# A change to a kernel

A Trainium2 kernel in raw Bass. Each change is traced through the code before it is run; then its result is given, and at the end why.

## The inputs

From the reference program:

~~~python
kernel_name = 'mk_sandwich_d1_jaxref_r8_0d89ff'
~~~

The reference program's inputs, by name, type and shape:

~~~text
L0_attn_x: float32 [16, 256, 128]
L0_attn_w_qkv: float32 [128, 384]
L0_attn_w_out: float32 [128, 128]
L0_attn_b_out: float32 [128]
L0_ffn_ln1_w: float32 [2, 128]
L0_ffn_ln1_b: float32 [2, 128]
L0_ffn_ln2_w: float32 [2, 128]
L0_ffn_ln2_b: float32 [2, 128]
L0_ffn_wq: float32 [2, 128, 128]
L0_ffn_wk: float32 [2, 128, 128]
L0_ffn_wv: float32 [2, 128, 128]
L0_ffn_wo: float32 [2, 128, 128]
L0_ffn_bq: float32 [2, 128]
L0_ffn_bk: float32 [2, 128]
L0_ffn_bv: float32 [2, 128]
L0_ffn_bo: float32 [2, 128]
L0_ffn_gate_w: float32 [2, 128, 8]
L0_ffn_gate_b: float32 [2, 8]
L0_ffn_e_w1: float32 [2, 8, 128, 512]
L0_ffn_e_b1: float32 [2, 8, 512]
L0_ffn_e_w2: float32 [2, 8, 512, 128]
L0_ffn_e_b2: float32 [2, 8, 128]
~~~

## The kernel

This version passes the check below. Parts that the changes do not touch are left out, as marked.

~~~python
from contextlib import ExitStack
import numpy as np
import concourse.bass as bass
from concourse import mybir
ALU = mybir.AluOpType
ACT = mybir.ActivationFunctionType
AX = mybir.AxisListType
F32 = mybir.dt.float32
BF16 = mybir.dt.bfloat16
I32 = mybir.dt.int32
U32 = mybir.dt.uint32
P = 128
H = 16
HD = P // H
HG = 4
NG = H // HG
E = 8
TOP = 2
EPS = 1e-5
SCALE = float(HD) ** -0.5
MASKED = -1e30
TERM = [(0, 0), (0, 1), (0, 2), (1, 0), (1, 1), (2, 0)]
TERMS = len(TERM)
ROWS = TERMS * HD
SHIFT = P - 2
NPRE, NRSTD, NRES, NSPLIT = 4, 4, 14, 3
STACK_DMAS = TERMS
NTOP, NPLACE = 6, 7
def need(eng, sem, value):
    if isinstance(value, int) and value <= 0:
        return
    eng.wait_ge(sem, value)
def build(nc, x_in, w_qk, w_v, w_o, b_qk, b_v, b_o, ln1, ln2, gate_w, gate_b, e_w1, e_b1, e_w2, e_b2, out):
    B, T, D = x_in.shape
    assert D == P and T == 2 * P and B % 2 == 0 and B >= 10
    L, _, _, DFF = e_w1.shape
    FC = DFF // P
    NT = B * 2
    MAXJ = B
    JOBS = TOP * B + E
    REG = (MAXJ + 1) * T
    pe, act, dve, pool, sp = nc.tensor, nc.scalar, nc.vector, nc.gpsimd, nc.sync
    with ExitStack() as ctx:
        def sb(name, shape, dt=F32):
            return ctx.enter_context(nc.sbuf_tensor(name, shape, dt))
        def sem(name):
            return ctx.enter_context(nc.semaphore(name))
        bank = [ctx.enter_context(nc.psum_tensor(f"bank{i}", [P, 512], F32)) for i in range(8)]
# ... lines 49 to 51 left out
        rank_bank, sum_bank = post_bank[:, T + 4 * E:T + 6 * E], post_bank[:, T + 6 * E:T + 7 * E]
        x_all = sb("x_all", [P, NT, P])
        f_all = sb("f_all", [P, NT, P])
        hT_all = sb("hT_all", [P, NT * P])
# ... lines 56 to 73 left out
        iota_e = sb("iota_e", [P, E])
        pre_st = sb("pre_st", [P, 2, 6])
        pre_mv = sb("pre_mv", [P, 2, 2, 2])
        pre_r = sb("pre_r", [P, 2, 2])
# ... lines 78 to 96 left out
        post_r = sb("post_r", [P, 2, 2])
        st2 = sb("st2", [P, 2, 6])
        mv2 = sb("mv2", [P, 2, 2, 2])
        r2 = sb("r2", [P, 2, 2])
# ... lines 101 to 113 left out
        before = sb("before", [P, P], BF16)
# ... lines 115 to 145 left out
        x_routed = nc.dram_tensor("x_routed", [E * REG + T, P], F32, kind="Internal").ap()
        y_routed = nc.dram_tensor("y_routed", [JOBS * T, P], F32, kind="Internal").ap()
# ... lines 148 to 151 left out
        expert_ld = [sem("expert_ld0"), sem("expert_ld1")]
        pre_stats, pre_rstd, xn_ok = sem("pre_stats"), sem("pre_rstd"), sem("xn_ok")
        xT_ps, xT_sb, qk_ps, v_ps = sem("xT_ps"), sem("xT_sb"), sem("qk_ps"), sem("v_ps")
        qkf_sb, split, v_sb = sem("qkf_sb"), sem("split"), sem("v_sb")
# ... lines 156 to 160 left out
        o1_ps, attn_n, o2_ps, onT_sb, o3_ps = sem("o1_ps"), sem("attn_n"), sem("o2_ps"), sem("onT_sb"), sem("o3_ps")
        res, post_rstd = sem("res"), sem("post_rstd")
        hT_ps, hT_sb, lg_ps, lg_sb = sem("hT_ps"), sem("hT_sb"), sem("lg_ps"), sem("lg_sb")
        gate_v, gate_a, gate_p = sem("gate_v"), sem("gate_a"), sem("gate_p")
# ... lines 165 to 176 left out
        SMALL = 12 * 16
# ... lines 178 to 180 left out
            def __init__(self, v, par, phase):
                self.v, self.par, self.phase = v, par, phase
                self.b = v - phase * B
        def item(step, d):
            n, par, phase, lo, hi = step
            if isinstance(n, int):
                v = n + d
                return Item(v, v % 2, v // B) if lo <= v < hi else None
            return Item(n + d, (par + d) % 2, phase)
        def step_phase(step):
            n, par, phase, lo, hi = step
            return 2 if lo == 2 * B else 1
        def group(step, k, lag):
            d, g = divmod(k - lag, NG)
            return item(step, d), g
        def run_steps(eng, slot, lo, hi):
            def peeled(a, b):
                for n in range(a, b):
                    for k in range(NG):
                        slot((n, n % 2, None, lo, hi), k)
            at = lo - (3 if hi == 3 * B else 2)
            for phase in range(lo // B, hi // B):
                first, last = phase * B + (6 if phase == 1 else 4), phase * B + B - (4 if phase == 2 else 2)
                peeled(at, first)
                with eng.Fori(first, last - 1, 2) as n:
                    for d in range(2):
                        for k in range(NG):
# ... lines 208 to 210 left out
        def alone(eng):
            eng.sem_inc(waited, 1)
        def unit(i, g, u):
            return 12 * i.v + 3 * g + u + 1
        def stack_ready(i):
            return 8 * STACK_DMAS * (i.v + (2 if i.par == 0 else 1))
        def rows_ready(i, g):
            return 32 * i.v + 16 * (g // 2 + 1)
# ... lines 219 to 257 left out
        def pe_values(i, g, half):
            G = 4 * i.v + g
# ... lines 260 to 272 left out
        def pe_max_T(i, g):
            G = 4 * i.v + g
            pe.wait_ge(negmax, 2 * G + 2)
            need(pe, mT_sb, G)
            o = mid_bank[0:2 * HG, 0:P].bitcast(BF16)
            for qb in range(2):
                m = nc.tensor.transpose(o[:, qb * P:(qb + 1) * P],
                                        mparts[:, g % 2, qb].rearrange("p a h -> p (a h)"), identb[:])
            m.then_inc(maxT_ps, 1)
        def pe_xT(i):
            pe.wait_ge(xn_ok, 2 * i.v + 2)
            need(pe, qkf_sb, 4 * i.v)
            for j in range(2):
                m = nc.tensor.transpose(pre_bank[:, j * P:(j + 1) * P], xn[:, i.par, j], ident[:])
            m.then_inc(xT_ps, 1)
        def pe_qk(i):
            pe.wait_ge(xT_sb, i.v + 1)
            if i.v - 4 >= B if isinstance(i.v, int) else i.phase > 0:
                pe.wait_ge(hT_sb, i.v - 4 - B + 1)
            for t in range(2):
                m = nc.tensor.matmul(pre_bank[:, t * T:(t + 1) * T], wqk_s[:, i.phase, t], xT[:, i.par],
                                     start=True, stop=True)
            m.then_inc(qk_ps, 1)
        def pe_v(i):
            for j in range(2):
                m = nc.tensor.matmul(v_bank[:, j * P:(j + 1) * P], xT[:, i.par, j * P:(j + 1) * P],
                                     wv_s[:, i.phase], start=True, stop=True)
            m.then_inc(v_ps, 1)
        def pe_o1(i, qb):
            if qb == 0:
                pe.wait_ge(ot_sb, 4 * i.v + 4)
                need(pe, res, NRES * (i.v - 1) + 1)
            else:
                pe.wait_ge(attn_n, 4 * i.v + 2)
            for g in range(NG):
                m = nc.tensor.transpose(post_bank[:, g * P:(g + 1) * P], oT[:, i.par, g, qb * P:(qb + 1) * P],
                                        ident[:])
            m.then_inc(o1_ps, 1)
        def pe_o2(i):
            pe.wait_ge(attn_n, 4 * i.v + 4)
            for qb in range(2):
                m = nc.tensor.transpose(post_bank[:, qb * P:(qb + 1) * P], on[:, i.par, qb], ident[:])
            m.then_inc(o2_ps, 1)
        def pe_o3(i):
            pe.wait_ge(onT_sb, i.v + 1)
            for qb in range(2):
                m = nc.tensor.matmul(post_bank[:, qb * P:(qb + 1) * P], onT[:, i.par, qb * P:(qb + 1) * P],
                                     wo_s[:, i.phase], start=True, stop=True)
            m.then_inc(o3_ps, 1)
        def pe_hT(i):
            pe.wait_ge(res, NRES * i.v + NRES)
            end = (2 if i.v < 2 * B else 3) * B if isinstance(i.v, int) else None
            pe.wait_ge(qkf_sb, 4 * (min(i.v + 4, end) if end else i.v + 4))
            for j in range(2):
                m = nc.tensor.transpose(pre_bank[:, T + j * P:T + (j + 1) * P], hn[:, i.par, j], ident[:])
            m.then_inc(hT_ps, 1)
        def pe_logits(i):
            pe.wait_ge(hT_sb, i.v - B + 1)
            need(pe, lg_sb, i.v - B)
            for j in range(2):
                m = nc.tensor.matmul(lg_bank[:, j * E:(j + 1) * E], hT[:, i.par, j * P:(j + 1) * P],
                                     gw_s[:, 0], start=True, stop=True)
            m.then_inc(lg_ps, 1)
        def pe_rank(i):
            u = i.v - B
            pe.wait_ge(placed, NPLACE * u + 2)
            a = either[:].rearrange("p t e -> p (t e)")
            nc.tensor.matmul(rank_bank, before[:], a, start=True, stop=False, skip_group_check=True)
            nc.tensor.matmul(rank_bank[:, E:2 * E], onesb[:], either[:, 0], start=False, stop=True,
                             skip_group_check=True)
            nc.tensor.matmul(sum_bank, onesb[:], either[:, 0], start=True, stop=False, skip_group_check=True)
            nc.tensor.matmul(sum_bank, onesb[:], either[:, 1], start=False, stop=True,
                             skip_group_check=True).then_inc(rank_ps, 1)
        def pe_slot(step, k):
            first = item(step, -4)
            cur, nxt, nxt2, old, older, oldest = (item(step, d) for d in (0, 1, 2, -1, -2, -3))
            (ie, ge), (iv, gv), (im, gm) = group(step, k, 2), group(step, k, 3), group(step, k, 1)
            if cur:
                pe_max(cur, k, 0)
            if ie:
                pe_scores(ie, ge, 0)
            if k == 0 and nxt:
                pe_qk(nxt)
            if k == 3 and old:
                if nxt:
                    pe.wait_ge(v_sb, nxt.v + 1)
                if oldest and oldest.phase == 1:
                    pe.wait_ge(lg_sb, oldest.v - B + 1)
                if first and first.phase == 1:
                    pe.wait_ge(placed, NPLACE * (first.v - B) + 4)
                pe_o1(old, 0)
            if im:
                pe_max_T(im, gm)
            if cur:
                pe_max(cur, k, 1)
            if ie:
                pe_scores(ie, ge, 1)
# ... lines 370 to 373 left out
            if k == 3 and older and older.phase > 0:
                pe_hT(older)
            if cur:
                pe_max(cur, k, 2)
            if ie:
                pe_scores(ie, ge, 2)
            if iv:
                pe_values(iv, gv, 1)
            if k == 0 and older:
                pe_o3(older)
            if k == 1 and older and (nxt or oldest and oldest.phase == 1):
                pe.wait_ge(res, NRES * older.v + 1)
            if k == 1 and oldest and oldest.phase == 1:
                pe_logits(oldest)
            if k == 1 and first and first.phase == 1:
                pe_rank(first)
            if k == 1 and nxt:
                pe_v(nxt)
            if k == 3 and older and older.phase > 0 and nxt2:
                pe.wait_ge(hT_sb, older.v - B + 1)
            if k == 3 and nxt2:
                pe_xT(nxt2)
            if k == 3 and old:
                pe_o1(old, 1)
        def act_exp(i, g, u):
            act.wait_ge(sT_ps, unit(i, g, u))
            if u == 0:
                need(act, pv_ps, 4 * i.v + g - 1)
            bk = exp_bank[(g + u) % 2]
            if u == 0:
                o, s = prob1[:, g % 2].rearrange("p h q -> p (h q)"), bk[:]
            else:
                o, s = prob0[:, g % 2, 2 * u - 2:2 * u].rearrange("p h q -> p (h q)"), bk[:]
            nc.scalar.activation(o, s, ACT.Exp, scale=SCALE).then_inc(exp_done, 1)
        def act_oT(i, g):
            act.wait_ge(pv_ps, 4 * i.v + g + 1)
            if g == 0:
                need(act, o1_ps, 2 * (i.v - 2) + 2)
            nc.scalar.copy(oT[:, i.par, g], pv_bank[:, 0:T]).then_inc(ot_sb, 1)
        def act_qk(i, t):
            if t == 0:
                act.wait_ge(qk_ps, i.v + 1)
                need(act, split, NSPLIT * (i.v - 1) + 1)
                need(act, stack_dma[i.par], stack_ready(i) - 16 * STACK_DMAS)
            for o in (qkf[:, t], parts[:, i.par, t, 0]):
                nc.scalar.activation(o, pre_bank[:, t * T:(t + 1) * T], ACT.Identity,
                                     bias=bqk_s[:, i.phase, t:t + 1]).then_inc(qkf_sb, 1)
        def act_part(i):
            act.wait_ge(split, NSPLIT * i.v + 1)
            nc.scalar.copy(parts[:, i.par, :, 1], rest[:]).then_inc(split, 1)
        def act_slot(step, k):
            cur, nxt, nxt2, old, older = (item(step, d) for d in (0, 1, 2, -1, -2))
            (ie, ge), (io, go) = group(step, k, 2), group(step, k, 4)
            if io:
# ... lines 428 to 452 left out
            if k == 0 and nxt:
                act_qk(nxt, 1)
            if k == 3 and nxt2:
                act.wait_ge(xT_ps, nxt2.v + 1)
                need(act, v_ps, nxt2.v - 1)
                nc.scalar.activation(xT[:, nxt2.par], pre_bank[:, 0:T], ACT.Identity,
                                     scale=ln1_s[:, nxt2.phase, 0:1], bias=ln1_s[:, nxt2.phase, 1:2])\
                  .then_inc(xT_sb, 1)
        def dve_reduce(i, g, u):
            dve.wait_ge(max_ps, unit(i, g, u))
            if u == 0:
                need(dve, negmax, 2 * (4 * i.v + g) - 2)
            bk = max_bank[(g + u) % 2]
            if u == 0:
                o, s = negm[:, g % 2, 0], bk[:].rearrange("p (h k) -> p h k", h=HG)
            else:
                o, s = negm[:, g % 2, 1, 2 * u - 2:2 * u], bk[:].rearrange("p (h k) -> p h k", h=2)
            nc.vector.tensor_reduce(o, s, AX.X, ALU.max, negate=True).then_inc(max_done, 1)
        def dve_split_max(i, g):
            G = 4 * i.v + g
            dve.wait_ge(max_done, unit(i, g, 2))
            need(dve, maxT_ps, G - 1)
            nc.vector.tensor_copy(mparts[:, g % 2, :, 0], negm[:, g % 2]).then_inc(negmax, 1)
            dve.wait_ge(negmax, 2 * G + 1)
            nc.vector.tensor_tensor(mparts[:, g % 2, :, 1], negm[:, g % 2], mparts[:, g % 2, :, 0],
                                    ALU.subtract).then_inc(negmax, 1)
        def dve_mT(i, g):
            dve.wait_ge(maxT_ps, 4 * i.v + g + 1)
            need(dve, row_dma[g % 2], rows_ready(i, g) - 16)
            nc.vector.tensor_copy(mT[:, g % 2], mid_bank[0:2 * HG, 0:P].bitcast(BF16)).then_inc(mT_sb, 1)
        def dve_norm(i, qb):
            dve.wait_ge(o1_ps, 2 * i.v + qb + 1)
            o = post_bank[:].rearrange("p (h c) -> p h c", c=32)
            need(dve, o2_ps, i.v - 1)
            nc.vector.reciprocal(rden[:, qb], o[:, :, HD]).then_inc(attn_n, 1)
            dve.wait_ge(attn_n, 4 * i.v + 2 * qb + 1)
            nc.vector.tensor_tensor(on[:, i.par, qb].rearrange("p (h d) -> p h d", d=HD), o[:, :, 0:HD],
                                    rden[:, qb].unsqueeze(2).to_broadcast([P, H, HD]),
                                    ALU.mult).then_inc(attn_n, 1)
        def dve_stats(src, st, s, base):
            need(dve, s, base)
            alone(dve)
            for j in range(2):
                nc.vector.bn_stats(st[:, j], src[j]).then_inc(s, 1)
        def dve_moments(st, mv, s, base):
            dve.wait_ge(s, base + 2)
            alone(dve)
            for j in range(2):
                nc.vector.bn_aggr(mv[:, j], st[:, j]).then_inc(s, 1)
        def tiles(t, i):
            return [t[:, bass.ds(2 * i.b + j, 1), :].rearrange("p a d -> p (a d)") for j in range(2)]
        def pair(t, i):
            return t[:, bass.ds(2 * i.b, 2), :]
        def dve_normal(dst, src, mv, r, s, last=1):
            for j in range(2):
                nc.vector.tensor_scalar(dst[j], src[j], mv[:, j, 0:1], r[:, j:j + 1],
                                        ALU.subtract, ALU.mult).then_inc(s, last if j else 1)
        def dve_residual(i):
            base = NRES * i.v
            dve.wait_ge(o3_ps, i.v + 1)
            nc.vector.tensor_tensor(att[:, i.par], post_bank[:, 0:T].rearrange("p (j d) -> p j d", j=2),
                                    bo_s[:, i.phase:i.phase + 1].to_broadcast([P, 2, P]),
                                    ALU.add).then_inc(res, 1)
            if i.phase > 0:
                dve.wait_ge(res, base + 1)
                nc.vector.tensor_tensor(pair(f_all, i), pair(f_all, i), att[:, i.par], ALU.add).then_inc(res, 1)
        def summed(i):
            return NRES * i.v + (2 if i.phase > 0 else 1)
        def dve_residual_stats(i):
            src = tiles(f_all, i) if i.phase > 0 else [att[:, i.par, j] for j in range(2)]
            dve_stats(src, post_st, res, summed(i))
        def dve_residual_moments(i):
            need(dve, post_rstd, NRSTD * (i.v - 2) + 2)
            dve_moments(post_st, post_mv[:, i.par], res, summed(i))
        def dve_normalise(i):
            dve.wait_ge(post_rstd, NRSTD * i.v + (2 if i.phase == 0 else NRSTD))
            if i.phase > 0:
                need(dve, hT_ps, i.v - B - 1)
                if i.phase == 1:
                    need(dve, hk_sb, i.v - B - 1)
                dve_normal([hn[:, i.par, j] for j in range(2)], tiles(f_all, i), post_mv[:, i.par],
                           post_r[:, i.par], res, NRES - 7)
            else:
                att_j = [att[:, i.par, j] for j in range(2)]
                dve_normal(att_j, att_j, post_mv[:, i.par], post_r[:, i.par], res)
        def dve_x(i):
            dve.wait_ge(res, NRES * i.v + 7)
            nc.vector.tensor_tensor(pair(x_all, i), pair(x_all, i), att[:, i.par], ALU.add).then_inc(res, 1)
        def dve_f(i):
            dve.wait_ge(post_rstd, NRSTD * i.v + NRSTD)
            dve_normal(tiles(f_all, i), tiles(x_all, i), mv2[:, i.par], r2[:, i.par], res)
        def dve_values(i):
            dve.wait_ge(v_ps, i.v + 1)
            need(dve, pv_ps, 4 * (i.v - 2) + 4)
            for j in range(2):
                m = nc.vector.tensor_tensor(vaug[:, i.par, j, :, 0:HD],
                                            v_bank[:, j * P:(j + 1) * P].rearrange("p (h d) -> p h d", h=H),
                                            bv_s[:, i.phase].rearrange("p (h d) -> p h d", h=H), ALU.add)
            m.then_inc(v_sb, 1)
        def dve_logits(i):
            dve.wait_ge(lg_ps, i.v - B + 1)
            need(dve, top, NTOP * (i.v - B))
            nc.vector.tensor_tensor(lgt[:], lg_bank.rearrange("p (j e) -> p j e", j=2),
                                    gb_s[:, 0:1].to_broadcast([P, 2, E]), ALU.add).then_inc(lg_sb, 1)
        def dve_top(i, piece):
            u = i.v - B
            at = NTOP * u
            if piece == 0:
                dve.wait_ge(lg_sb, u + 1)
                need(dve, top, at)
                alone(dve)
                for j in range(2):
                    nc.vector.max(out=mx[:, j], in_=lgt[:, j]).then_inc(top, 1)
            elif piece == 1:
                dve.wait_ge(top, at + 2)
                alone(dve)
                for j in range(2):
                    nc.vector.max_index(out=mi[:, j], in_max=mx[:, j], in_values=lgt[:, j]).then_inc(top, 1)
                gap = gap_all[:, bass.ds(2 * i.b, 2)]
                nc.vector.tensor_tensor(gap, mx[:, :, 1], mx[:, :, 0], ALU.subtract).then_inc(top, 1)
            else:
                dve.wait_ge(top, at + 4)
                alone(dve)
                nc.vector.tensor_copy(expert_all[:, bass.ds(2 * i.b, 2)], mi[:, :, 0:TOP]).then_inc(top, 1)
        def dve_place(i, piece):
            u = i.v - B
            at = NPLACE * u
            expert = expert_all[:, bass.ds(2 * i.b, 2)]
            place = place_all[:, bass.ds(2 * i.b, 2)]
            if piece == 0:
                dve.wait_ge(top, NTOP * u + NTOP)
                need(dve, placed, at)
                alone(dve)
                nc.vector.tensor_tensor(onehot[:].rearrange("p t r e -> p (t r) e"),
                                        expert.rearrange("p t r -> p (t r)").unsqueeze(2)
                                        .to_broadcast([P, 2 * TOP, E]),
                                        iota_e[:].unsqueeze(1).to_broadcast([P, 2 * TOP, E]),
                                        ALU.is_equal).then_inc(placed, 1)
            elif piece == 1:
                dve.wait_ge(placed, at + 1)
                need(dve, rank_ps, u)
                nc.vector.tensor_tensor(either[:], onehot[:, :, 0], onehot[:, :, 1], ALU.add).then_inc(placed, 1)
            elif piece == 2:
                dve.wait_ge(rank_ps, u + 1)
                nc.vector.tensor_tensor(places[:], rank_bank.rearrange("p (t e) -> p t e", t=2),
                                        counts[:].unsqueeze(1).to_broadcast([P, 2, E]), ALU.add)\
                  .then_inc(placed, 1)
                dve.wait_ge(placed, at + 3)
                nc.vector.tensor_tensor(counts[:], sum_bank, counts[:], ALU.add).then_inc(placed, 1)
            elif piece == 3:
                dve.wait_ge(placed, at + 4)
                for t in range(2):
                    m = nc.vector.tensor_tensor(picked[:, t], onehot[:, t],
                                                places[:, t:t + 1].to_broadcast([P, TOP, E]), ALU.mult)
                m.then_inc(placed, 1)
            elif piece == 4:
                dve.wait_ge(placed, at + 5)
                nc.vector.tensor_reduce(place, picked[:], AX.X, ALU.add).then_inc(placed, 1)
            else:
                dve.wait_ge(placed, at + 6)
                need(dve, x_sent[i.par], sent(i) - 16 * 2 * TOP)
                nc.vector.scalar_tensor_tensor(out=x_at[:, i.par], in0=expert, scalar=float(REG), in1=place,
                                               op0=ALU.mult, op1=ALU.add).then_inc(placed, 1)
        def sent(i):
            return 8 * 2 * TOP * (i.v - B + (2 if i.par == 0 else 1))
        def dve_combine(i, rank):
            u = i.v - 2 * B
            if rank == 0:
                dve.wait_ge(y_fetch[i.par], fetched(i))
            else:
                dve.wait_ge(combined, 4 * u + 2)
            for t, f in enumerate(tiles(f_all, i)):
                nc.vector.scalar_tensor_tensor(out=f, in0=y_got[:, i.par, t, rank],
                                               scalar=weight_all[:, bass.ds(2 * i.b + t, 1), rank], in1=f,
                                               op0=ALU.mult, op1=ALU.add).then_inc(combined, 1)
        def fetched(i):
            return 8 * 2 * TOP * (i.v - 2 * B + (2 if i.par == 0 else 1))
        def dve_mean(i):
            dve.wait_ge(hT_sb, i.v - B + 1)
            nc.vector.tensor_reduce(hmean[:, bass.ds(i.b, 1)], hT_all[:, bass.ds(i.b * T, T)], AX.X,
                                    ALU.add).then_inc(lg_sb, 1)
        def dve_input(i):
            if i.phase == 0:
                dve.wait_ge(*((x_first, 16) if isinstance(i.v, int) and i.v < 4 else (x_rest, 16)))
            elif i.phase == 1:
                dve.wait_ge(res, NRES * (i.v - B) + NRES)
            else:
                dve.wait_ge(combined, 4 * (i.v - 2 * B) + 4)
            return tiles(x_all if i.phase == 0 else f_all, i)
        def dve_slot(step, k):
            cur, nxt, nxt2, old, older, oldest, first = (item(step, d) for d in (0, 1, 2, -1, -2, -3, -4))
            im, gm = group(step, k, 1)
            ranked, placing = oldest and oldest.phase == 1, first and first.phase == 1
            if cur:
                dve_reduce(cur, k, 0)
            if im:
                dve_mT(im, gm)
            if k == 0 and older:
                dve_norm(older, 1)
            if k == 1 and older:
                dve_residual(older)
            if k == 3 and nxt2:
                dve.wait_ge(pre_rstd, 2 * nxt2.v + 2)
                need(dve, xT_ps, nxt2.v - 1)
                dve_normal([xn[:, nxt2.par, j] for j in range(2)], tiles(x_all if nxt2.phase == 0 else f_all, nxt2),
                           pre_mv[:, nxt2.par], pre_r[:, nxt2.par], xn_ok)
            if k == 2 and nxt2:
                dve_stats(dve_input(nxt2), pre_st, pre_stats, NPRE * nxt2.v)
            if k == 3 and ranked:
                dve_top(oldest, 0)
            if k == 3 and placing:
                dve_place(first, 3)
            if cur:
                dve_reduce(cur, k, 1)
            if k == 2 and nxt2:
                need(dve, pre_rstd, 2 * (nxt2.v - 2) + 2)
                dve_moments(pre_st, pre_mv[:, nxt2.par], pre_stats, NPRE * nxt2.v)
            if k == 1 and older:
                dve_residual_stats(older)
            if k == 0 and placing:
                dve_place(first, 0)
            if k == 3 and ranked:
                dve_top(oldest, 1)
            if k == 3 and placing:
                dve_place(first, 4)
            if k == 2 and older:
                dve_normalise(older)
            if k == 3 and older and older.phase == 0:
                dve_stats(tiles(x_all, older), st2, res, NRES * older.v + 8)
            if k == 3 and old:
                dve_norm(old, 0)
            if k == 0 and oldest and oldest.phase == 2:
                dve_mean(oldest)
            if cur:
                dve_reduce(cur, k, 2)
                dve_split_max(cur, k)
            if k == 0 and oldest and oldest.phase == 0:
                dve_f(oldest)
            if k == 1 and older:
                dve_residual_moments(older)
            if k == 2 and nxt:
                dve_values(nxt)
            if k == 2 and placing:
                dve_place(first, 2)
            if k == 2 and ranked:
                dve_logits(oldest)
            if k < TOP and nxt2 and nxt2.phase == 2:
                dve_combine(nxt2, k)
            if k == 0 and placing:
                dve_place(first, 1)
            if k == 3 and ranked:
                dve_top(oldest, 2)
            if k == 3 and placing:
                dve_place(first, 5)
            if k == 2 and older and older.phase == 0:
                dve_x(older)
            if k == 3 and older and older.phase == 0:
                need(dve, post_rstd, NRSTD * (older.v - 2) + 4)
                dve_moments(st2, mv2[:, older.par], res, NRES * older.v + 8)
        def pool_rstd(mv, r, s, base, last=1):
            alone(pool)
            nc.gpsimd.tensor_scalar(r, mv[:, :, 1], EPS, None, ALU.add).then_inc(s, 1)
            pool.wait_ge(s, base + 1)
            nc.gpsimd.tensor_tensor(r, r, power[:], ALU.pow).then_inc(s, last)
        def pool_select(i, g, u):
            pool.wait_ge(exp_done, unit(i, g, 2 * u))
            alone(pool)
            t = prob1[:, g % 2] if u == 0 else prob0[:, g % 2, :, 0:P]
            nc.gpsimd.affine_select(out=t, in_=t, compare_op=ALU.is_ge, fill=0.0, base=0,
                                    pattern=[[0, HG], [1, P]], channel_multiplier=-1).then_inc(sel_done, 1)
        def pool_rest(i):
            base = NSPLIT * i.v
            pool.wait_ge(qkf_sb, 4 * i.v + 4)
            need(pool, split, base)
            alone(pool)
            nc.gpsimd.tensor_tensor(rest[:], qkf[:], parts[:, i.par, :, 0], ALU.subtract).then_inc(split, 1)
        def pool_part(i):
            pool.wait_ge(split, NSPLIT * i.v + 2)
            alone(pool)
            nc.gpsimd.tensor_tensor(parts[:, i.par, :, 2], rest[:], parts[:, i.par, :, 1],
                                    ALU.subtract).then_inc(split, 1)
        def pool_send(i, n):
            t, rank = divmod(n, TOP)
            if n == 0:
                pool.wait_ge(placed, NPLACE * (i.v - B) + NPLACE)
                pool.wait_ge(hk_sb, i.v - B + 1)
                alone(pool)
            nc.gpsimd.indirect_dma_start(
                x_routed, bass.IndirectOffsetOnAxis(ap=x_at[:, i.par, t, rank:rank + 1], axis=0),
                hk[:, i.par, t], None).then_inc(x_sent[i.par], 16)
        def pool_fetch(i, n):
            u = i.v - 2 * B
            t, rank = divmod(n, TOP)
            if n == 0:
                pool.wait_ge(table, NTABLE)
                if isinstance(i.v, int) and i.b < 2:
                    for par in range(2):
                        pool.wait_ge(y_sent[par], 8 * JOBS)
                need(pool, combined, 4 * (u - 1))
                need(pool, y_fetch[i.par], fetched(i) - 16 * 2 * TOP)
                alone(pool)
                nc.gpsimd.tensor_copy(y_at[:, i.par], y_at_all[:, bass.ds(2 * i.b, 2)]).then_inc(fetch_at, 1)
                pool.wait_ge(fetch_at, u + 1)
                alone(pool)
            nc.gpsimd.indirect_dma_start(
                y_got[:, i.par, t, rank], None, y_routed,
                bass.IndirectOffsetOnAxis(ap=y_at[:, i.par, t, rank:rank + 1], axis=0))\
                .then_inc(y_fetch[i.par], 16)
        def pool_slot(step, k):
            nxt, nxt2, older, oldest, first = (item(step, d) for d in (1, 2, -2, -3, -4))
            ie, ge = group(step, k, 2)
            if k == 2 and older:
                pool.wait_ge(res, summed(older) + 4)
                pool_rstd(post_mv[:, older.par], post_r[:, older.par], post_rstd, NRSTD * older.v,
                          1 if older.phase == 0 else NRSTD - 1)
            if k == 0 and oldest and oldest.phase == 0:
                pool.wait_ge(res, NRES * oldest.v + 12)
                pool_rstd(mv2[:, oldest.par], r2[:, oldest.par], post_rstd, NRSTD * oldest.v + 2)
            if ie:
                pool_select(ie, ge, 0)
            if k == 2 and nxt2:
                pool.wait_ge(pre_stats, NPRE * nxt2.v + 4)
                need(pool, xn_ok, 2 * (nxt2.v - 2) + 2)
                pool_rstd(pre_mv[:, nxt2.par], pre_r[:, nxt2.par], pre_rstd, 2 * nxt2.v)
            if ie:
                pool_select(ie, ge, 1)
            if k == 0 and nxt:
                pool_rest(nxt)
            if k == 1 and nxt:
                pool_part(nxt)
            nxt3 = item(step, 3) if step_phase(step) == 2 else None
            if nxt3:
                pool_fetch(nxt3, k)
            sending = first if k == 3 else item(step, -5)
            if sending and sending.phase == 1:
                pool_send(sending, (k + 1) % NG)
            if k == 3 and oldest and oldest.phase == 1:
                pool.wait_ge(res, NRES * oldest.v + NRES)
                need(pool, x_sent[oldest.par], sent(oldest) - 16 * 2 * TOP)
                alone(pool)
                nc.gpsimd.tensor_copy(hk[:, oldest.par], hn[:, oldest.par]).then_inc(hk_sb, 1)
        def sp_stack(i):
            sp.wait_ge(split, NSPLIT * i.v + NSPLIT)
            need(sp, sT_ps, 12 * (i.v - 2) + 12)
            alone(sp)
            qk = parts[:, i.par].rearrange("p w a t -> p (w a) t")
            for t, (a, b) in enumerate(TERM):
                sp.dma_start(stack[t * HD:(t + 1) * HD, i.par].rearrange("p h w t -> p (h w) t"),
                             qk[:, a:b + 4:b + 3 - a]).then_inc(stack_dma[i.par], 16)
        def sp_slot(step, k):
            nxt = item(step, 1)
            im, gm = group(step, k, 1)
            if im:
                sp.wait_ge(mT_sb, 4 * im.v + gm + 1)
                alone(sp)
                need(sp, sT_ps, 12 * (im.v - 2) + 3 * gm + 3)
                alone(sp)
                sp.dma_start(stack[SHIFT:P, im.par, HG * gm:HG * (gm + 1), 0],
                             mT[:, gm % 2, :]).then_inc(row_dma[gm % 2], 16)
            if k == 2 and nxt:
                sp_stack(nxt)
        block = ctx.enter_context(nc.Block())
        RUNS = [(0, 2 * B), (2 * B, 3 * B)]
        CHOSEN, G0 = 12, 15
        NTABLE_JOBS, NTABLE = 18, 26
        def dve_tables():
            n = [0]
            def step(ins):
                n[0] += 1
                ins.then_inc(table, 1)
                dve.wait_ge(table, n[0])
            def view(shape):
                size = int(np.prod(shape[1:]))
                names = "abc"[:len(shape) - 1]
                spec = "p (" + " ".join(names) + ") -> p " + " ".join(names)
                return tb[:, 0:size].rearrange(spec, **dict(zip(names[1:], shape[2:])))
            dve.wait_ge(placed, NPLACE * B)
            t = view([P, E, MAXJ])
            step(nc.vector.tensor_copy(t, counts[:].unsqueeze(2).to_broadcast([P, E, MAXJ])))
            step(nc.vector.scalar_tensor_tensor(out=t, in0=t, scalar=1.0 / T,
                                                in1=iota_j[:, 0:MAXJ].unsqueeze(1).to_broadcast([P, E, MAXJ]),
                                                op0=ALU.mult, op1=ALU.is_gt))
            step(nc.vector.tensor_reduce(nj[:], t, AX.X, ALU.add))
            t = view([P, E, E])
            step(nc.vector.tensor_tensor(t, earlier[:], nj[:].unsqueeze(1).to_broadcast([P, E, E]), ALU.mult))
            step(nc.vector.tensor_reduce(js[:], t, AX.X, ALU.add))
            step(nc.vector.tensor_tensor(total[:], js[:, E - 1:E], nj[:, E - 1:E], ALU.add))
            t = view([P, JOBS, E])
            mask, start, row, spare, idle = (jt[:, i] for i in range(5))
            jobs_wide = iota_j[:].unsqueeze(2).to_broadcast([P, JOBS, E])
            starts = js[:].unsqueeze(1).to_broadcast([P, JOBS, E])
            step(nc.vector.tensor_tensor(t, jobs_wide, starts, ALU.is_ge))
            step(nc.vector.tensor_reduce(mask, t, AX.X, ALU.add))
            step(nc.vector.tensor_tensor(t, t, starts, ALU.mult))
            step(nc.vector.tensor_reduce(start, t, AX.X, ALU.max))
            step(nc.vector.tensor_scalar(job_e[:], mask, 1.0, None, ALU.subtract))
            step(nc.vector.tensor_tensor(row, iota_j[:], start, ALU.subtract))
            step(nc.vector.tensor_scalar(spare, mask, 1.0, float(REG), ALU.subtract, ALU.mult))
            step(nc.vector.scalar_tensor_tensor(out=row, in0=row, scalar=float(T), in1=spare, op0=ALU.mult,
                                                op1=ALU.add))
            step(nc.vector.tensor_tensor(idle, iota_j[:], total[:].to_broadcast([P, JOBS]), ALU.is_ge))
            step(nc.vector.tensor_scalar(row, row, float(E * REG), None, ALU.min))
            step(nc.vector.scalar_tensor_tensor(out=job_row[:], in0=idle, scalar=float(E * REG), in1=row,
                                                op0=ALU.mult, op1=ALU.max))
            step(nc.vector.scalar_tensor_tensor(out=pad_row[:], in0=iota_e[:], scalar=float(REG), in1=counts[:],
                                                op0=ALU.mult, op1=ALU.add))
            assert n[0] == NTABLE_JOBS
            t = view([P, NT * TOP, E])
            flat = [a[:].rearrange("p t r -> p (t r)") for a in (expert_all, place_all, y_at_all)]
            step(nc.vector.tensor_copy(t, flat[0].unsqueeze(2).to_broadcast([P, NT * TOP, E])))
            step(nc.vector.tensor_tensor(t, t, iota_e[:].unsqueeze(1).to_broadcast([P, NT * TOP, E]), ALU.is_equal))
            step(nc.vector.tensor_tensor(t, t, js[:].unsqueeze(1).to_broadcast([P, NT * TOP, E]), ALU.mult))
            step(nc.vector.tensor_reduce(flat[0], t, AX.X, ALU.add))
            step(nc.vector.scalar_tensor_tensor(out=flat[2], in0=flat[0], scalar=float(T), in1=flat[1],
                                                op0=ALU.mult, op1=ALU.add))
            dve.wait_ge(gate_a, 1)
            step(nc.vector.tensor_scalar(weight_all[:, :, 0], gap_all[:], 1.0, None, ALU.add))
            step(nc.vector.reciprocal(weight_all[:, :, 0], weight_all[:, :, 0]))
            step(nc.vector.tensor_tensor(weight_all[:, :, 1], gap_all[:], weight_all[:, :, 0], ALU.mult))
            assert n[0] == NTABLE
        def act_gap():
            act.wait_ge(top, NTOP * B)
            nc.scalar.activation(gap_all[:], gap_all[:], ACT.Exp).then_inc(gate_a, 1)
        def dve_gate():
            n = [0]
            N = B
            dve.wait_ge(lg_sb, 2 * B)
            nc.vector.tensor_tensor(gtmp[:, 0], hmean[:].unsqueeze(2).to_broadcast([P, B, E]),
                                    gw_s[:, 1:2].to_broadcast([P, B, E]), ALU.mult).then_inc(gate_p, 1)
            dve.wait_ge(gate_p, 2)
            lg = logits[:]
            nc.vector.scalar_tensor_tensor(out=lg, in0=pre_bank[:, 0:B * E].rearrange("p (b e) -> p b e", e=E),
                                           scalar=1.0 / T, in1=gb_s[:, 1:2].to_broadcast([P, B, E]),
                                           op0=ALU.mult, op1=ALU.add).then_inc(gate_p, 1)
            dve.wait_ge(gate_p, 3)
            def step(ins):
                n[0] += 1
                ins.then_inc(gate_v, 1)
                dve.wait_ge(gate_v, n[0])
            def wide(i):
                return gsm[:, i, 0:N].unsqueeze(2).to_broadcast([P, N, E])
            iota = iota_e[:].unsqueeze(1).to_broadcast([P, N, E])
            cur = lg
            for r in range(2):
                t, oh = gtmp[:, 1, 0:N], gtmp[:, 2, 0:N]
                step(nc.vector.tensor_reduce(gsm[:, r, 0:N], cur, AX.X, ALU.max))
                step(nc.vector.tensor_tensor(t, cur, wide(r), ALU.is_equal))
                step(nc.vector.scalar_tensor_tensor(out=t, in0=t, scalar=-100.0, in1=iota, op0=ALU.mult,
                                                    op1=ALU.add))
                step(nc.vector.tensor_reduce(gsm[:, 2 + r, 0:N], t, AX.X, ALU.min))
                if r == 0:
                    step(nc.vector.tensor_tensor(oh, t, wide(2 + r), ALU.is_equal))
                    step(nc.vector.scalar_tensor_tensor(out=gtmp[:, 3, 0:N], in0=oh, scalar=-3e38, in1=lg,
                                                        op0=ALU.mult, op1=ALU.add))
                    cur = gtmp[:, 3, 0:N]
            step(nc.vector.tensor_tensor(gsm[:, 4, 0:N], gsm[:, 1, 0:N], gsm[:, 0, 0:N], ALU.subtract))
            step(nc.vector.tensor_scalar(chosen[:], gsm[:, 2:4, 0:N], 100.0, None, ALU.add))
# ... lines 910 to 915 left out
        def act_gate():
            act.wait_ge(gate_v, CHOSEN - 1)
            N = B
            nc.scalar.activation(gsm[:, 5, 0:N], gsm[:, 4, 0:N], ACT.Exp).then_inc(gate_a, 1)
        def pe_gate():
            pe.wait_ge(gate_p, 1)
            nc.tensor.matmul(pre_bank[:, 0:B * E], ones[:], gtmp[:, 0, 0:B].rearrange("p b e -> p (b e)"),
                             start=True, stop=True).then_inc(gate_p, 1)
        def pe_hidden(j, par, rows):
            pe.wait_ge(w1_got, j + 1)
            need(pe, gelu_done, FC * (j - 1))
            for c in range(FC):
                m = nc.tensor.matmul(bank[2 * par + c // 2][:, (c % 2) * T:(c % 2 + 1) * T],
                                     w1_job[:, par, c * P:(c + 1) * P], rows, start=True, stop=True)
                if c % 2:
                    m.then_inc(h_ps, 1)
        def pe_output(j, par):
            pe.wait_ge(w2_got, j + 1)
            pe.wait_ge(gelu_done, FC * j + FC)
            need(pe, acc, 2 * (j - 1))
            for t in range(2):
                for c in range(FC):
                    m = nc.tensor.matmul(bank[4 + par][:, t * P:(t + 1) * P],
                                         hid[:, par, c, t * P:(t + 1) * P], w2_job[:, par, c],
                                         start=(c == 0), stop=(c == FC - 1))
            m.then_inc(y_ps, 1)
        def act_gelu(j, par):
            need(act, y_ps, j - 1)
            act.wait_ge(b1_got, j + 1)
            for c in range(FC):
                if c % 2 == 0:
                    act.wait_ge(h_ps, 2 * j + c // 2 + 1)
                nc.scalar.activation(hid[:, par, c], bank[2 * par + c // 2][:, (c % 2) * T:(c % 2 + 1) * T],
                                     ACT.Gelu, bias=b1_job[:, par, c:c + 1]).then_inc(gelu_done, 1)
        def pool_w1(j, par, table_entry):
            e = nc.gpsimd.value_load(table_entry, min_val=0, max_val=E - 1)
            need(pool, h_ps, 2 * j - 2)
            alone(pool)
            nc.gpsimd.tensor_copy(w1_job[:, par:par + 1], w1_s[:, bass.ds(e, 1)]).then_inc(w1_got, 1)
        def dve_w2(layer, j, par, e):
            need(dve, y_ps, j - 1)
            need(dve, acc if layer == 0 else bias_add,
                 2 * j - 2 if layer == 0 else j - 1 - JOBS)
            alone(dve)
            nc.vector.tensor_copy(w2_job[:, par:par + 1], w2_s[:, bass.ds(e, 1)])
            nc.vector.tensor_copy(b2_job[:, par:par + 1], b2_all[:, bass.ds(e, 1)]).then_inc(w2_got, 1)
        def dve_b1(layer, j, par, e):
            need(dve, gelu_done, FC * (j - 1))
            alone(dve)
            nc.vector.tensor_copy(b1_job[:, par:par + 1], b1_s[:, layer, bass.ds(e, 1)]).then_inc(b1_got, 1)
        def expert_of(table_entry):
            return nc.vector.value_load(table_entry, min_val=0, max_val=E - 1)
        def run_jobs(eng, body, ahead=2):
            for j in range(2):
                body(j, j)
            with eng.Fori(2, JOBS - ahead - 1, 2) as j:
                for par in range(2):
                    body(j + par, par)
            for j in range(JOBS - ahead, JOBS):
                body(j, j % 2)
        def ahead(j, d):
            return not isinstance(j, int) or j + d < JOBS
        def times(j, par):
            return 8 * (j + (2 if par == 0 else 1))
        def pe_jobs():
            def rows_T(j, par):
                pe.wait_ge(x_got[par], times(j, par))
                need(pe, xjT_sb, j - 1)
                for t in range(2):
                    m = nc.tensor.transpose(bank[6 + par][:, t * P:(t + 1) * P], xj[:, par, t], ident[:])
                m.then_inc(xjT_ps, 1)
            def hidden(j, par):
                pe.wait_ge(xjT_sb, j + 1)
                pe_hidden(j, par, xjT[:, par])
            def body(j, par):
                if ahead(j, 2):
                    rows_T(j + 2, par)
                if ahead(j, 1):
                    hidden(j + 1, 1 - par)
                pe_output(j, par)
# ... lines 996 to 1001 left out
            def rows_T(j, par):
                act.wait_ge(xjT_ps, j + 1)
                need(act, h_ps, 2 * j - 2)
                nc.scalar.activation(xjT[:, par], bank[6 + par][:, 0:T], ACT.Identity,
                                     scale=ln2_s[:, 0, 0:1], bias=ln2_s[:, 0, 1:2]).then_inc(xjT_sb, 1)
            def body(j, par):
                if ahead(j, 2):
                    rows_T(j + 2, par)
                if ahead(j, 1):
                    act_gelu(j + 1, 1 - par)
# ... lines 1012 to 1015 left out
        def entry(table, j):
            return table[0:1, j:j + 1] if isinstance(j, int) else table[0:1, bass.ds(j, 1)]
        def pool_jobs():
            def body(j, par):
                if ahead(j, 2):
                    pool_w1(j + 2, par, entry(job_e, j + 2))
            pool.wait_ge(expert_ld[0], 32)
            pool.wait_ge(table, NTABLE_JOBS)
            for j in range(2):
                pool_w1(j, j, entry(job_e, j))
            run_jobs(pool, body)
        def dve_jobs():
            def body(j, par):
                if ahead(j, 2):
                    e = expert_of(entry(job_e, j + 2))
                    dve_b1(0, j + 2, par, e)
                dve.wait_ge(y_ps, j + 1)
                need(dve, y_sent[par], times(j, par) - 16)
                nc.vector.tensor_tensor(yj[:, par], bank[4 + par][:, 0:T].rearrange("p (t d) -> p t d", t=2),
                                        b2_job[:, par:par + 1].to_broadcast([P, 2, P]),
                                        ALU.add).then_inc(acc, 2)
                if ahead(j, 2):
                    dve_w2(0, j + 2, par, e)
# ... lines 1039 to 1045 left out
            def load(j, par):
                row = nc.sync.value_load(entry(job_row, j), min_val=0, max_val=E * REG)
                need(sp, xjT_ps, j - 1)
                alone(sp)
                sp.dma_start(xj[:, par], x_routed[bass.ds(row, T)].rearrange("(t p) d -> p t d", p=P))\
                  .then_inc(x_got[par], 16)
            def body(j, par):
                if ahead(j, 4):
                    load(j + 4, par)
                sp.wait_ge(acc, 2 * j + 2)
                alone(sp)
                at = bass.ds(j * T, T)
                sp.dma_start(y_routed[at].rearrange("(t p) d -> p t d", p=P), yj[:, par]).then_inc(y_sent[par], 16)
# ... lines 1059 to 1071 left out
            def rows(b):
                return hT_all[:, bass.ds(b * T, T)]
            def body(b, last):
                j = JOBS + TOP * b
                pe_hidden(j + 1, 1, rows(b))
                pe_output(j, 0)
                if not last:
                    pe_hidden(j + 2, 0, rows(b + 1))
                pe_output(j + 1, 1)
# ... lines 1081 to 1086 left out
        def act_experts():
            with act.Fori(0, B) as b:
                for r in range(TOP):
                    act_gelu(JOBS + TOP * b + r, r)
        def pool_experts():
            pool.wait_ge(gate_v, CHOSEN)
            pool.wait_ge(expert_ld[1], 32)
            with pool.Fori(0, B) as b:
                for r in range(TOP):
                    pool_w1(JOBS + TOP * b + r, r, chosen[0:1, r, bass.ds(b, 1)])
# ... lines 1097 to 1130 left out
        def _(_):
            sp.dma_start(x_all[:, 0:8], x_dram[:, 0:8]).then_inc(x_first, 16)
            for t, d in ((wqk_s, w_qk), (bqk_s, b_qk), (ln1_s, ln1), (wv_s, w_v), (wo_s, w_o)):
                sp.dma_start(t[:], d).then_inc(small_ld, 16)
            sp.dma_start(x_all[:, 8:NT], x_dram[:, 8:NT]).then_inc(x_rest, 16)
            sp.wait_ge(qstack_ok, 1)
            sp.wait_ge(vconst_ok, 7)
# ... lines 1138 to 1142 left out
            with sp.Fori(0, B) as b:
                sp.wait_ge(fin_x, b + 1)
                alone(sp)
                sp.dma_start(out_dram[:, bass.ds(2 * b, 2), :], x_all[:, bass.ds(2 * b, 2), :]).then_inc(out_dma, 16)
            sp.wait_ge(out_dma, 16 * B)
        @block.gpsimd
# ... lines 1149 to 1185 left out
            def load_experts(l):
                act.dma_start(w1_s[:], e_w1[l].rearrange("e d f -> d e f")).then_inc(expert_ld[l], 16)
                act.dma_start(w2_s[:].rearrange("p e c d -> p (e c) d"),
                              e_w2[l].rearrange("e (c p) d -> p (e c) d", p=P)).then_inc(expert_ld[l], 16)
# ... lines 1190 to 1201 left out
        def _(_):
# ... lines 1203 to 1219 left out
            def final(n):
                for par in range(2):
                    i = Item(n + par, par, 0)
                    dve_stats(tiles(f_all, i), st2, fin_v, 4 * i.v)
                    dve_moments(st2, mv2[:, par], fin_v, 4 * i.v)
                for par in range(2):
                    i = Item(n + par, par, 0)
                    dve.wait_ge(fin_p, 2 * i.v + 2)
                    dve_normal([hn[:, par, j] for j in range(2)], tiles(f_all, i), mv2[:, par], r2[:, par], fin_n)
                    dve.wait_ge(fin_n, 2 * i.v + 2)
                    nc.vector.tensor_tensor(pair(x_all, i), pair(x_all, i), hn[:, par], ALU.add).then_inc(fin_x, 1)
            with dve.Fori(0, B - 1, 2) as n:
                final(n)
        @block.tensor
        def _(_):
            pe.wait_ge(const_ok, 12)
            pe.wait_ge(vconst_ok, 7)
            pe.wait_ge(small_ld, SMALL)
            run_steps(pe, pe_slot, *RUNS[0])
            pe_jobs()
            run_steps(pe, pe_slot, *RUNS[1])
            pe_gate()
            pe_experts()
def kernel(**inputs):
# ... lines 1244 to 1249 left out
    def by_feature(w):
        return w.reshape(-1, H, HD).transpose(0, 2, 1).reshape(w.shape)
    def rows(vectors):
        return np.stack(vectors)
    def columns(vectors):
        return np.stack(vectors, axis=-1)
# ... lines 1256 to 1279 left out
    args = [nc.dram_tensor(k, v.shape, mybir.dt.from_np(v.dtype), kind="ExternalInput").ap()
            for k, v in arrays.items()]
    out = nc.dram_tensor("out", x.shape, F32, kind="ExternalOutput").ap()
# ... lines 1283 to 1286 left out
~~~

## The check

Each version is built for the chip and then run in the instruction-level simulator with its race detector on. The run must end, and the outputs must be finite and agree with the reference within bounds. A version can fail by a data race, a semaphore race, a deadlock, NaN or inf, wrong values, a read of memory that it has not written, or a refusal by the build. The simulator fills memory that was never written with NaN and refuses most reads of bytes that still belong to an earlier tile. The race detector takes semaphore waits and drains, with what follows from them, as order. Queue order serves between TensorE's matmuls and transposes, except in the row-tile case below; on another engine it does not order a compute instruction's write after an earlier compute instruction's read, whatever the distance. It also counts as data races, when nothing orders them, two engines on one PSUM bank and 32-partition quadrant, reads included; two matmuls from different row tiles of one tiling mode into one bank and quadrant; and two Pool instructions in which different Q7 cores both read or both write the same 16 partitions, the cores being counted from each operand's start partition. A wait on an engine's compute instruction covers its earlier compute instructions. Most reads of SBUF or PSUM bytes last written under another tensor's name are refused, padding included.

## Change 1, to the kernel above

~~~diff
--- before.py
+++ after.py
@@ -651,61 +651,63 @@
                 dve_norm(older, 1)
             if k == 1 and older:
                 dve_residual(older)
+            if k == 2 and nxt2:
+                dve_stats(dve_input(nxt2), pre_st, pre_stats, NPRE * nxt2.v)
             if k == 3 and nxt2:
                 dve.wait_ge(pre_rstd, 2 * nxt2.v + 2)
                 need(dve, xT_ps, nxt2.v - 1)
                 dve_normal([xn[:, nxt2.par, j] for j in range(2)], tiles(x_all if nxt2.phase == 0 else f_all, nxt2),
                            pre_mv[:, nxt2.par], pre_r[:, nxt2.par], xn_ok)
-            if k == 2 and nxt2:
-                dve_stats(dve_input(nxt2), pre_st, pre_stats, NPRE * nxt2.v)
             if k == 3 and ranked:
                 dve_top(oldest, 0)
             if k == 3 and placing:
                 dve_place(first, 3)
             if cur:
                 dve_reduce(cur, k, 1)
+            if k == 0 and placing:
+                dve_place(first, 0)
+            if k == 0 and oldest and oldest.phase == 2:
+                dve_mean(oldest)
+            if k == 1 and older:
+                dve_residual_stats(older)
             if k == 2 and nxt2:
                 need(dve, pre_rstd, 2 * (nxt2.v - 2) + 2)
                 dve_moments(pre_st, pre_mv[:, nxt2.par], pre_stats, NPRE * nxt2.v)
-            if k == 1 and older:
-                dve_residual_stats(older)
-            if k == 0 and placing:
-                dve_place(first, 0)
-            if k == 3 and ranked:
-                dve_top(oldest, 1)
-            if k == 3 and placing:
-                dve_place(first, 4)
-            if k == 2 and older:
-                dve_normalise(older)
-            if k == 3 and older and older.phase == 0:
-                dve_stats(tiles(x_all, older), st2, res, NRES * older.v + 8)
-            if k == 3 and old:
-                dve_norm(old, 0)
-            if k == 0 and oldest and oldest.phase == 2:
-                dve_mean(oldest)
-            if cur:
-                dve_reduce(cur, k, 2)
-                dve_split_max(cur, k)
-            if k == 0 and oldest and oldest.phase == 0:
-                dve_f(oldest)
-            if k == 1 and older:
-                dve_residual_moments(older)
             if k == 2 and nxt:
                 dve_values(nxt)
             if k == 2 and placing:
                 dve_place(first, 2)
             if k == 2 and ranked:
                 dve_logits(oldest)
-            if k < TOP and nxt2 and nxt2.phase == 2:
-                dve_combine(nxt2, k)
+            if k == 2 and older:
+                dve_normalise(older)
+            if k == 3 and ranked:
+                dve_top(oldest, 1)
+            if k == 3 and placing:
+                dve_place(first, 4)
+            if k == 3 and older and older.phase == 0:
+                dve_stats(tiles(x_all, older), st2, res, NRES * older.v + 8)
+            if k == 3 and old:
+                dve_norm(old, 0)
+            if cur:
+                dve_reduce(cur, k, 2)
+                dve_split_max(cur, k)
+            if k == 0 and nxt2 and nxt2.phase == 2:
+                dve_combine(nxt2, 0)
+            if k == 0 and oldest and oldest.phase == 0:
+                dve_f(oldest)
             if k == 0 and placing:
                 dve_place(first, 1)
+            if k == 1 and nxt2 and nxt2.phase == 2:
+                dve_combine(nxt2, 1)
+            if k == 1 and older:
+                dve_residual_moments(older)
+            if k == 2 and older and older.phase == 0:
+                dve_x(older)
             if k == 3 and ranked:
                 dve_top(oldest, 2)
             if k == 3 and placing:
                 dve_place(first, 5)
-            if k == 2 and older and older.phase == 0:
-                dve_x(older)
             if k == 3 and older and older.phase == 0:
                 need(dve, post_rstd, NRSTD * (older.v - 2) + 4)
                 dve_moments(st2, mv2[:, older.par], res, NRES * older.v + 8)
~~~

### Trace

1. Hunk by hunk, all inside `dve_slot`.
- `dve_stats(dve_input(nxt2))` (k==2) moves above `dve_normal` (k==3): `pre_st`, `pre_stats`, `xn`.
- `dve_place(first, 0)`, `dve_mean` and `dve_residual_stats` are rearranged around `dve_moments`: `onehot`, `hmean`, `post_st`.
- `dve_values`, `dve_place(first, 2)` and `dve_logits` (k==2) move above `dve_normalise` and above `dve_reduce(cur, k, 2)`/`dve_split_max`: `post_bank` slices, `vaug`, `places`, `counts`, `lgt`; `v_sb`, `placed`, `lg_sb`.
- The k==3 group `top 1`, `place 4`, `stats`, `norm` is relisted.
- `dve_combine` is split into k==0 and k==1; the k==1 half now precedes `dve_residual_moments`.
- `dve_x` (k==2) moves above `dve_top 2`/`dve_place 5` (k==3).
No buffer, shape, wait or increment changes.

2. Projection onto each k, since blocks of different k never meet in one slot.
- k=0, before: reduce0, mT, norm1, reduce1, place0, mean, reduce2, split, f, combine0, place1. After: the same with combine0 ahead of f. `dve_f` needs `oldest.phase == 0` and combine0 needs `nxt2.phase == 2`; RUNS keeps phase 2 in its own run, so they never coexist.
- k=3: normal, top0, place3, reduce1, top1, place4, stats, norm0, reduce2, split, top2, place5, moments. This is identical on both sides.
- k=1: only combine1 and residual_moments swap.
- k=2, before: stats, reduce1, moments, normalise, reduce2, split, values, place2, logits, x. After: stats, reduce1, moments, values, place2, logits, normalise, reduce2, split, x.

3. k=1 swap. Combine1 waits `combined, 4 * u + 2`, supplied by both combine0 increments at k=0; for u=0 that is 2, for u=1 it is 6. It writes the `f_all` tiles of `nxt2`, while moments reads `post_st` and writes `post_mv`. The consumer `dve_input` waits `4 * (i.v - 2 * B) + 4`. `res` gets no increment from combine, so its count stays put.

4. Could values now wait on work that needs reduce2? It waits `v_ps >= nxt.v+1` (PE slot k=1) and `pv_ps >= 4*(nxt.v-2)+4`, which is old's group 3. With lag 3, `divmod(-1, 4)` at k=2 gives old, g=3: `pe_values(iv, gv, 1)` in PE slot k=2, behind `pe_max(cur, k, 2)`. At n=10, the value is 4*9+4 = 40.
Unit (2,2) uses `max_bank[(2+2)%2]` = bank 0, as does unit (2,0); recycling that bank requires reduce0, issued earlier in this DVE slot. Unit (2,1) recycles the bank of (1,2), reduced in slot k=1. The guard lines of `pe_max` are left out.

5. Other links to that `pv_ps`. `pe_max_T` at k=2 needs negmax for cur g=1 (split at k=1). `act_exp` for cur g=0 needs `pv_ps` only through old g=2, produced in PE k=1. `pool_select` for old g=3 sits in Pool k=1, ahead of any k=2 rstd. The row DMA for cur g=0 needs mT of DVE k=1. None of the printed links uses normalise, reduce2 or split of this slot. Parts of `act_slot`, `pe_scores` and `pe_values` are left out and not guessed at.

6. Edges: at step n=-1, values(0) needs `v_ps >= 1`; PE k=1 issues `pe_v(0)`, and the `pv_ps` need is -4, skipped. In the run-one tail nxt is None, so values vanishes; place2 and logits wait on PE k=1, whose `pe_rank` needs place1 of DVE k=0.

7. PSUM conflict? PE k=1 issues logits, rank, v in that order. DVE keeps values, place2, logits, so where nxt exists `v_ps` covers all three writes; otherwise `rank_ps` covers logits. The Trainium skill's PSUM page makes two engines on one bank and quadrant an error. The next o1 writer at PE k=3 waits `v_sb`, `lg_sb` and `placed ... + 4`, increments that still follow the reads.

8. Did anything lean on `v_sb`, `lg_sb` or `placed` covering normalise, reduce2 or split? `pe_hT` waits `res, NRES * i.v + NRES`; `pe_max_T` waits `negmax, 2 * G + 2`. Neither takes its order from the moved semaphores.

9. Same-engine hazards; the Vector page says the DRAIN does not make read-after-write safe. `dve_x` now follows split but keeps `wait_ge(res, +7)`, covering normalise. Normalise waits `post_rstd`, which Pool raises after `res, summed + 4`. Logits' overwrite of `lgt` follows `need(dve, top, NTOP * (i.v - B))`; place2's overwrite of `places` follows place0's `need(dve, placed, at)`. The counts on `res`, `placed` and `top` keep their order.

10. Weighing: the only real moves are at k=2 and one swap at k=1, each with explicit waits. The riskiest is values before reduce2, closed by unit (2,2) reusing the bank that reduce0 empties. A pass is the forecast, with a residual deadlock risk in unseen lines.

Verdict before the run: it passes the check (chance of passing: 92 in 100).

### Result

The version passed the check.

## Why change 1 passed

A near version deadlocked:

~~~text
DeadlockException: Deadlock detected!
simulate(): machine quiescent with 5 timeline(s) still parked — deadlock:
  Core 0: DVE waits for an instruction of its own.
  The program has branches, so an instruction said to be still to come may never run.
  Core 0: DVE is stuck at I-9099 (EventSemaphore, just before kernel.py:496): combined (Sem171) is 2 and must be >= 4. DVE I-9103 (TensorScalarPtr, kernel.py:625) would add 1, but comes 3 instructions after this wait, on the same engine; 37 more instructions would add to it.
[cut]
~~~

From that version to this one (the hunks that bear on the fault; one other is left out):

~~~diff
--- before.py
+++ after.py
@@ -652,4 +652,6 @@
             if k == 1 and older:
                 dve_residual(older)
+            if k == 2 and nxt2:
+                dve_stats(dve_input(nxt2), pre_st, pre_stats, NPRE * nxt2.v)
             if k == 3 and nxt2:
                 dve.wait_ge(pre_rstd, 2 * nxt2.v + 2)
@@ -663,32 +665,13 @@
             if cur:
                 dve_reduce(cur, k, 1)
+            if k == 0 and placing:
+                dve_place(first, 0)
+            if k == 0 and oldest and oldest.phase == 2:
+                dve_mean(oldest)
+            if k == 1 and older:
+                dve_residual_stats(older)
             if k == 2 and nxt2:
                 need(dve, pre_rstd, 2 * (nxt2.v - 2) + 2)
                 dve_moments(pre_st, pre_mv[:, nxt2.par], pre_stats, NPRE * nxt2.v)
-            if k == 1 and older:
-                dve_residual_stats(older)
-            if k == 0 and placing:
-                dve_place(first, 0)
-            if k == 3 and ranked:
-                dve_top(oldest, 1)
-            if k == 3 and placing:
-                dve_place(first, 4)
-            if k == 2 and older:
-                dve_normalise(older)
-            if k == 3 and older and older.phase == 0:
-                dve_stats(tiles(x_all, older), st2, res, NRES * older.v + 8)
-            if k == 3 and old:
-                dve_norm(old, 0)
-            if k == 0 and oldest and oldest.phase == 2:
-                dve_mean(oldest)
-            if cur:
-                dve_reduce(cur, k, 2)
-                dve_split_max(cur, k)
-            if k == 0 and oldest and oldest.phase == 0:
-                dve_f(oldest)
-            if k == 1 and older:
-                dve_residual_moments(older)
-            if k == 1 and nxt2:
-                dve_stats(dve_input(nxt2), pre_st, pre_stats, NPRE * nxt2.v)
             if k == 2 and nxt:
                 dve_values(nxt)
~~~

The easiest place to break is the order of the `dve_combine` halves and the `dve_stats` call that reads their `f_all` tiles. For phase 2, `dve_input` waits `combined` at `4 * (i.v - 2 * B) + 4`. DVE alone supplies those increments: two at k 0 and two at k 1. DVE issues in order, so the wait must follow both halves.

This version keeps `if k == 2 and nxt2: dve_stats(dve_input(nxt2), ...)` in a later slot than `dve_combine(nxt2, 1)`. For the first phase-2 item, `combined` goes 0, 2, 4 before the wait for 4. Swapping `dve_combine(nxt2, 1)` with `dve_residual_moments` stays inside k 1.

The near version had `if k == 1 and nxt2: dve_stats(...)` ahead of `dve_combine(nxt2, k)`. Its message shows exactly that: `combined` is 2 and must be >= 4, and DVE I-9103, later on the same engine, would add 1. The rule, from the code and the message, is that an in-order engine cannot wait for its own later increment.

The other real move, `dve_values`, `dve_place(first, 2)` and `dve_logits` ahead of `dve_reduce(cur, k, 2)`, keeps its waits; their printed producers in PE slots k 1 and k 2 do not need that reduction.

The trace in hindsight. The forecast was right. Step 2's projection by k, with step 3's counts, decides it: combine0 gives 2 and combine1 gives 4 for u=0. Step 3 quotes the consumer's `4 * (i.v - 2 * B) + 4` but does not spell out that `dve_stats` stays at k 2, after both halves; that is the point the near version broke. Step 10 instead named values before reduce2 as riskiest.



Steps 4 and 5 rested partly on left-out guards in `pe_max`, `pe_scores`, `pe_values` and `act_slot`, and said so; the pass settles the residual deadlock doubt for the simulator. Nothing here was run on a chip.

To carry over. When reordering guarded blocks in an unrolled slot function, project the order per slot index and check that every wait on a semaphore the same engine raises comes after enough of that engine's own increments.
